# First product's opening contraction blocks issued as interleaved 64-row half matmuls over four PSUM banks

A Trainium2 kernel in raw Bass, reviewed for correctness before it was run.

## The reference

~~~python
import numpy as np
import jax
import jax.numpy as jnp
def _softmax(x, axis=-1):
    return jax.nn.softmax(x, axis=axis)
def _gelu(x):
    return jax.nn.gelu(x, approximate=True)
def _silu(x):
    return jax.nn.silu(x)
def _sigmoid(x):
    return jax.nn.sigmoid(x)
def _layernorm(x, axis=-1, eps=1e-05):
    m = jnp.mean(x, axis=axis, keepdims=True)
    v = jnp.var(x, axis=axis, keepdims=True)
    return (x - m) / jnp.sqrt(v + eps)
def _scatter_add(tgt, idx, src, axis=0):
    return tgt.at[idx].add(src)
def _segment_sum(src, seg, n):
    return jax.ops.segment_sum(src, seg, n)
kernel_name = 'mk_cond_resid_d2_seqx_r4_ffe75e'
def setup_inputs(seed: int=0):
    np.random.seed(seed)
    _w = jnp.asarray
    def _rec_inputs():
        import jax
        import jax.numpy as jnp
        _rk = jax.random.key(seed)
        x = -0.000125 + 0.9999 * jax.random.normal(jax.random.fold_in(_rk, 1), (8, 256, 1024), jnp.float32)
        _lenS = 256 - jax.random.randint(jax.random.fold_in(_rk, 7), (8,), 0, max(1, 256 // 4) + 1, jnp.int32)
        _lenS2 = 256 - jax.random.randint(jax.random.fold_in(_rk, 8), (8,), 0, max(1, 256 // 4) + 1, jnp.int32)
        itok_B_0_2 = jax.random.randint(jax.random.fold_in(_rk, 11), (8,), 0, 3, jnp.int32)
        itok_B_0_23 = jax.random.randint(jax.random.fold_in(_rk, 12), (8,), 0, 24, jnp.int32)
        return (x, itok_B_0_2, itok_B_0_23)
    x, itok_B_0_2, itok_B_0_23 = _rec_inputs()
    def _L0_cond_setup():
        import jax, jax.numpy as jnp
        import numpy as np
        B, S, D_IN, D_OUT = (4, 512, 1024, 1024)
        R, NUM_LABELERS = (32, 5)
        LORA_SCALING = 16 / 32
        key = jax.random.key(seed)
        k1, k2, k3, k4, k5 = jax.random.split(key, 5)
        x = jax.random.normal(k1, (B, S, D_IN), dtype=jnp.float32)
        labeler_index = jax.random.randint(k2, (B,), 0, NUM_LABELERS, dtype=jnp.int64)
        W = jax.random.normal(k3, (D_OUT, D_IN), dtype=jnp.float32) * 0.02
        lora_A = jax.random.normal(k4, (NUM_LABELERS, D_IN, R), dtype=jnp.float32) * 0.02
        lora_B_w = jax.random.normal(k5, (D_OUT, R), dtype=jnp.float32) * 0.02
        return {'x': x, 'labeler_index': labeler_index, 'W': W, 'lora_A': lora_A, 'lora_B_w': lora_B_w}
    _L0_cond_all = _L0_cond_setup()
    _L0_cond_in = {k: v for k, v in _L0_cond_all.items() if k in ('W', 'lora_A', 'lora_B_w')}
    del _L0_cond_all
    def _L1_cond_setup():
        import jax, jax.numpy as jnp
        import numpy as np
        R = 16
        ALPHA = 32
        SCALING = ALPHA / R
        SLOTS = 32
        IN_F = 1024
        OUT_F = 1024
        B, T = (8, 256)
        key = jax.random.key(seed)
        k1, k2, k3, k4, k5, k6 = jax.random.split(key, 6)
        x = jax.random.normal(k1, (B, T, IN_F), dtype=jnp.float32)
        adapter_mapping = jax.random.randint(k2, (B,), 0, SLOTS, dtype=jnp.int32)
        W = jax.random.normal(k3, (OUT_F, IN_F), dtype=jnp.float32) * 0.02
        b = jax.random.normal(k4, (OUT_F,), dtype=jnp.float32) * 0.02
        lora_As = jax.random.normal(k5, (SLOTS, IN_F, R), dtype=jnp.float32) * 0.02
        lora_Bs = jax.random.normal(k6, (SLOTS, R, OUT_F), dtype=jnp.float32) * 0.02
        return {'x': x, 'adapter_mapping': adapter_mapping, 'W': W, 'b': b, 'lora_As': lora_As, 'lora_Bs': lora_Bs}
    _L1_cond_all = _L1_cond_setup()
    _L1_cond_in = {k: v for k, v in _L1_cond_all.items() if k in ('W', 'b', 'lora_As', 'lora_Bs')}
    del _L1_cond_all
    return {'x': x, 'itok_B_0_2': itok_B_0_2, 'itok_B_0_23': itok_B_0_23, 'L0_cond_W': _L0_cond_in['W'], 'L0_cond_lora_A': _L0_cond_in['lora_A'], 'L0_cond_lora_B_w': _L0_cond_in['lora_B_w'], 'L1_cond_W': _L1_cond_in['W'], 'L1_cond_b': _L1_cond_in['b'], 'L1_cond_lora_As': _L1_cond_in['lora_As'], 'L1_cond_lora_Bs': _L1_cond_in['lora_Bs']}
def reference(x, itok_B_0_2, itok_B_0_23, L0_cond_W, L0_cond_lora_A, L0_cond_lora_B_w, L1_cond_W, L1_cond_b, L1_cond_lora_As, L1_cond_lora_Bs):
    import jax
    import jax.numpy as jnp
    def _L0_cond_ref(x, labeler_index, W, lora_A, lora_B_w):
        import jax, jax.numpy as jnp
        import numpy as np
        B, S, D_IN, D_OUT = (4, 512, 1024, 1024)
        R, NUM_LABELERS = (32, 5)
        LORA_SCALING = 16 / 32
        base = jnp.einsum('bsi,oi->bso', x, W)
        labelers_A = lora_A[labeler_index]
        low = jnp.einsum('bsi,bir->bsr', x, labelers_A)
        delta = jnp.einsum('bsr,or->bso', low, lora_B_w) * LORA_SCALING
        return base + delta
    def _L1_cond_ref(x, adapter_mapping, W, b, lora_As, lora_Bs):
        import jax, jax.numpy as jnp
        import numpy as np
        R = 16
        ALPHA = 32
        SCALING = ALPHA / R
        SLOTS = 32
        IN_F = 1024
        OUT_F = 1024
        B, T = (8, 256)
        base_out = jnp.einsum('bti,oi->bto', x, W) + b
        A = lora_As[adapter_mapping]
        Bm = lora_Bs[adapter_mapping]
        lora_h = jnp.einsum('bti,bir->btr', x, A)
        lora_out = jnp.einsum('btr,bro->bto', lora_h, Bm)
        return base_out + lora_out * SCALING
    x = x + _L0_cond_ref(x, itok_B_0_2, L0_cond_W, L0_cond_lora_A, L0_cond_lora_B_w)
    x = x + _L1_cond_ref(x, itok_B_0_23, L1_cond_W, L1_cond_b, L1_cond_lora_As, L1_cond_lora_Bs)
    return x
_drawn_inputs = setup_inputs
def setup_inputs(seed=0):
    import zlib
    import numpy as np
    out = dict(_drawn_inputs(seed))
    spreads = {}
    factors = {'L1_cond_b': 5.047}
    for name, (base, spread) in spreads.items():
        noise = np.random.default_rng([zlib.crc32(name.encode()), seed]).standard_normal(out[name].shape)
        drawn = base * np.exp(spread * noise) if base else spread * noise
        out[name] = jnp.asarray(drawn.astype(out[name].dtype))
    for name, factor in factors.items():
        out[name] = (out[name] * factor).astype(out[name].dtype)
    return out
~~~

## The kernel before

This version passed the check below.

Parts that the change does not touch are left out, as marked.

~~~python
import itertools
from contextlib import ExitStack
import concourse.bass as bass
from concourse import mybir
ACT = mybir.ActivationFunctionType
ALU = mybir.AluOpType
F32 = mybir.dt.float32
F32R = mybir.dt.float32r
T = 512
NK = 8
NO = 8
R = 32
NB = 8
NRAW = 2
LOAD_RATE = 300.0
SLOW = 1.08
WARM = 8
S0, S1 = 16.0 / 32.0, 32.0 / 16.0
PASSES = ((0, 0), (0, 1), (1, 0))
ORDER = (("A11", "B11"), ("A12", "B21"), ("S1", "T1"), ("S4", "B22"), ("S2", "T2"), ("S3", "T3"), ("A22", "T4"))
class Token:
    def __init__(self):
        self.sem = self.value = self.end = None
        self.due = 1e9
        self.made = False
class Job:
    def __init__(self, lane, waits, emit, token, took):
        self.lane, self.waits, self.emit, self.token, self.took = lane, waits, emit, token, took
        self.due = 1e9
        self.kb = self.lead = 0
class Plan:
    def __init__(self):
        self.jobs = []
    def put(self, lane, waits, emit, token, took):
        for t in waits:
            assert t.made
        token.made = True
        self.jobs.append(Job(lane, list(waits), emit, token, took))
    def rehearse(self, first_matmul):
        now = first_matmul
        for job in self.jobs:
            if job.lane == "pe":
                job.due = now
                now += job.took
        for job in reversed(self.jobs):
            if job.lane != "pe":
                job.due = min(job.due, job.token.due - job.took - job.kb / LOAD_RATE - job.lead)
            for t in job.waits:
                t.due = min(t.due, job.due)
        lanes = {n: [j for j in self.jobs if j.lane == n] for n in ("act", "dve", "pool", "sp")}
        tensor = [j for j in self.jobs if j.lane == "pe"]
        free = dict.fromkeys(list(lanes) + ["pe"], 0.0)
        free["pe"], queue, at_pe, loads = first_matmul, 2.2, 0, 0
        order = {n: [] for n in lanes}
        waiting = {n: list(j) for n, j in lanes.items()}
# ... lines 56 to 59 left out
        while at_pe < len(tensor) or any(waiting.values()):
# ... lines 61 to 68 left out
            if at_pe < len(tensor):
                r = ready(tensor[at_pe])
                if r is not None and (best is None or max(r, free["pe"]) <= best[0]):
                    best = (max(r, free["pe"]), "pe", tensor[at_pe])
            at, n, job = best
            free[n] = at + job.took * (SLOW if n in ("act", "dve") else 1.0)
            if n == "pe":
                at_pe += 1
                job.token.end = free[n] + 0.25
# ... lines 78 to 93 left out
def bass_blocks(nc, x, labels, w0, a0, b0, w1, bias, a1, b1, out):
    ctx = ExitStack()
    with ctx:
        def sb(name, shape, dt, where=None):
            return (where or ctx).enter_context(nc.sbuf_tensor(name, shape, dt))
        def sem(name):
            return ctx.enter_context(nc.semaphore(name))
# ... lines 101 to 118 left out
        keep = {n: sb("keep_" + n, [128, 4, 512], F32) for n in ("w", "s1", "s5")}
        ar = [[sb(f"ar{h}{j}", [128, 4, 4, 128], F32R) for j in "hl"] for h in range(2)]
        br = [sb(f"br{j}", [128, NB, 512], F32R) for j in "hl"]
        side = [sb(f"side{j}", [128, 2, 512], F32R) for j in "hl"]
# ... lines 123 to 135 left out
        ps = [ctx.enter_context(nc.psum_tensor(f"ps{i}", [128, 512], F32)) for i in range(8)]
# ... lines 137 to 143 left out
        counts, tokens, label = {}, {}, {}
        plan = Plan()
        def tk(*name):
            return tokens.setdefault(name, Token())
        def alias(name, other):
            tokens[name] = tk(*other)
        def act(waits, emit, token, took):
            plan.put("act", waits, emit, token, took)
        def dve(waits, emit, token, took):
            plan.put("dve", waits, emit, token, took)
        def pool(waits, emit, token, took):
            plan.put("pool", waits, emit, token, took)
        def transfer(waits, pairs, s, token, kb, numbers=(), top=0, count=1):
            def emit(eng):
# ... lines 158 to 160 left out
                for dst, src in pairs():
                    eng.dma_start(dst, src).then_inc(s, 16)
            plan.put("sp", list(waits) + ([tk("labels")] if numbers else []), emit, token, 0.45 * count)
            plan.jobs[-1].kb = kb
            counts[s] = counts.get(s, 0) + 16 * count
            token.sem, token.value = s, counts[s]
        bank_free = {}
        opened = set()
        def pe(out_ap, lhs, rhs, start, waits=(), name=None):
            n = 1
            for s in rhs.shape[1:]:
                n *= s
            plan.put("pe", waits, (out_ap, lhs, rhs, start), tk(*name) if name else Token(), max(n / 2400 + 0.0133, 0.107))
            plan.jobs[-1].named = bool(name)
        def take(bank):
            return bank_free.pop(bank, [])
# ... lines 177 to 188 left out
            dve([h], lambda e: e.tensor_tensor(lo, src, hi.bitcast(F32), ALU.subtract), l, 0.15 + 0.54 * wide)
        def same(name, ks):
            for k in ks[1:]:
                alias(name + (k,), name + (ks[0],))
            return tk(*name, ks[0])
        def split_a(n, ks):
            stage, name = n // 7, ORDER[n % 7][0]
            part = slice(ks[0], ks[-1] + 1)
            src = where[stage, name][:, part, :].rearrange("p k (o c) -> p o k c", o=4)
            spare = [] if n < 2 else [tk("ct", 0, 0)] if n == 2 else [tk("P", n - 2, 3)]
            hi, lo = (ar[n % 2][j][:, :, part, :] for j in range(2))
            split([tk("f", stage, name, k) for k in ks], spare, src, hi, lo, same(("A", 0, n), ks), same(("A", 1, n), ks), len(ks))
        def slot(n, k):
            return (4 * n + k) % NB
        def split_b(n, ks):
            stage, name = n // 7, ORDER[n % 7][1]
            src = where[stage, name][:, ks[0]:ks[-1] + 1, :]
            used = [4 * n + k - NB for k in ks]
            spare = [tk("Bk", m // 4, m % 4) for m in used if m >= 0]
            hi, lo = (br[j][:, slot(n, ks[0]):slot(n, ks[-1]) + 1, :] for j in range(2))
            split([tk("f", stage, name, k) for k in ks], spare, src, hi, lo, same(("B", 0, n), ks), same(("B", 1, n), ks), len(ks))
        def b_tile(n, k, j):
            return br[j][:, slot(n, k), :]
        PAIRS = ((0, 1), (2, 3))
        def split_operands(n, groups=PAIRS):
            for ks in groups:
                split_b(n, ks)
                split_a(n, ks)
        def combine(stage, name, one, other, op, place, spare, groups=PAIRS):
            where[stage, name] = place
            for ks in groups:
                part = slice(ks[0], ks[-1] + 1)
                ins = [where[stage, b][:, part, :] for b in (one, other)]
                dve([tk("f", stage, b, k) for b in (one, other) for k in ks] + [t for k in ks for t in spare(k)],
                    lambda e, part=part, ins=ins: e.tensor_tensor(place[:, part, :], ins[0], ins[1], op),
                    same(("f", stage, name), ks), 0.15 + 0.54 * len(ks))
        def side_tiles(stage, name, ks, spare):
            src = where[stage, name][:, ks[0]:ks[-1] + 1, :]
            hi, lo = (side[j][:, :, :] for j in range(2))
            split([tk("f", stage, name, k) for k in ks], spare, src, hi, lo, same(("side", 0, stage), ks), same(("side", 1, stage), ks), len(ks))
        def xbank(stage, i):
            return 4 * (stage % 2) + i
        def ybank(stage, i):
            return 4 - 4 * (stage % 2) + i
        def bank_of(n, i):
            stage, p = n // 7, n % 7
            if p in (0, 4, 5, 6):
                return xbank(stage, i)
            turn = ((0, 1, 1, 0) if p == 1 else (1, 0, 1, 0)) if stage == 0 else (1, 3, 1, 3) if p == 2 else (0, 1, 3, 2)
            return ybank(stage, turn[i])
        def step(n, i, k, end=None, passes=PASSES, cols=slice(0, 512), other=None, more=()):
            p, bank = n % 7, bank_of(n, i) if other is None else other
            fresh = p < 4 or other is not None
            for a, b in passes:
                begins = k == 0 and (a, b) == (0, 0)
                waits = [tk("A", a, n, k), tk("B", b, n, k)]
                if (n, k, a, b) == (0, 0, 0, 0):
                    waits = [tk("Ac", 0, 0), tk("B", 0, 0, 0), tk("Bc", 0, 0)] if i == 0 else waits
                if begins and (n, i) not in opened:
                    waits = (take(bank) if fresh else [tk("kept", n - 4 if p == 4 else n - 1, i)]) + waits
                    waits = waits + list(more)
                last_one = (a, b) == (1, 0)
                name = end if last_one and end else ("Bk", n, k) if last_one and i == 3 and n else None
                pe(ps[bank][:, cols], ar[n % 2][a][:, i, k, :], b_tile(n, k, b)[:, cols],
                   begins and fresh and (n, i) not in opened, waits, name)
        def tile(n, i, keep_it=False, since=0):
            for k in range(since, 4):
                step(n, i, k, ("P", n, i) if k == 3 else None)
            if i == 3:
                alias(("Bk", n, 3), ("P", n, 3))
            if keep_it:
                kept(n, i, tk("P", n, i))
        def store(stage, block, i, c, a, done, cols):
            transfer([done], lambda: [(out[2 * (stage - 1) + c, 4 * a + i][:, cols], keep[block][:, i, cols])], s_keep[block, i],
                     tk("stored", stage, block, i, c, a), 256)
        def kept(n, i, done, half=None):
            stage, p, bank = n // 7, n % 7, bank_of(n, i)
            cols = slice(0, 512) if half is None else slice(256 * half, 256 * half + 256)
            z = ps[bank][:, cols]
            token = tk("kept", n, i) if half is None else tk("kept", n, i, half)
            s1, s5, w = (where[b, stage][:, i, cols] for b in ("s1", "s5", "w"))
            def add(waits, dst, other, a):
                if stage == 0:
                    dve(waits, lambda e: e.tensor_tensor(dst, z, other, ALU.add), token, 0.72)
                else:
                    dve(waits + [tk("bias")], lambda e: e.scalar_tensor_tensor(
                        out=dst, in0=z, scalar=bias_t[:, 4 * a + i:4 * a + i + 1], in1=other, op0=ALU.add, op1=ALU.add), token, 0.76)
            def matrix(name):
                for s in (1, 2):
                    tokens["f", s, name, i] = token
            if p == 0:
                spare = {0: [], 1: small_done, 2: [tk("stored", 1, "s1", i, 0, 1)] if stage == 2 else []}[stage]
                act([done] + spare, lambda e: e.activation(s1, z, ACT.Copy), token, 0.65)
            elif p == 1:
                add([done, tk("kept", n - 1, i)], s1, s1, 0)
                bank_free[bank] = [token]
                if stage == 0:
                    matrix("A11")
                else:
                    store(stage, "s1", i, 0, 0, token, cols)
            elif p == 2:
                spare = {0: [], 1: small_done, 2: [tk("stored", 1, "s5", i, 1, 1)] if stage == 2 else []}[stage]
                act([done] + spare, lambda e: e.activation(s5, z, ACT.Copy), token, 0.65)
                bank_free[bank] = [token]
            elif p == 3:
                used = [tk("B", 1, n - 1, i), tk("f", stage, "T2", i)]
                dve([done, tk("kept", n - 1, i)] + used, lambda e: e.tensor_tensor(w, z, s5, ALU.add), token, 0.72)
                bank_free[bank] = [token]
            elif p == 4:
                add([done, tk("kept", n - 1, i)], w, w, 0)
                if stage == 0:
                    matrix("A21")
                else:
                    store(stage, "w", i, 1, 0, token, cols)
            elif p == 5:
                add([done] + ([tk("s5b", stage, i)] if stage else [tk("kept", n - 2, i)]), s5, s5, 1)
                if stage == 0:
                    matrix("A22")
                else:
                    store(stage, "s5", i, 1, 1, token, cols)
            else:
                if stage == 0:
                    act([done], lambda e: e.activation(mb["21"][:, i, :], z, ACT.Copy), token, 0.65)
                    matrix("A12")
                else:
                    act([done, tk("bias"), tk("stored", stage, "s1", i, 0, 0)], lambda e: e.activation(
                        s1, z, ACT.Identity, bias=bias_t[:, 4 + i:5 + i]), token, 0.7)
                    store(stage, "s1", i, 0, 1, token, cols)
                bank_free[bank] = [token]
        small_done = [tk("ctile", 0), tk("ctile", 1), tk("dn", 3), tk("sum", "d2")]
        where["s1", 0], where["s5", 0], where["w", 0] = mb["11"], mb["22"], mb["12"]
# ... lines 320 to 347 left out
        def load_w(name, k, due=1e9):
# ... lines 349 to 353 left out
            transfer([], lambda: [(wb[name][:, k, :], src)], s_tile[name, k], loaded, 256)
            plan.jobs[-1].due = due
            if diag and not (name in ("A11", "B11") and k == 0):
                block = wb[name][:, k, 128 * k:128 * k + 128]
# ... lines 358 to 366 left out
        def corner_rest(ap):
            return ap[:, 0:1, :], ap[:, 1:4, :], ap
        turn = itertools.count(-100)
        def read_label(i):
            def emit(eng):
                label[i] = eng.value_load(label_t[:, i:i + 1], min_val=0, max_val=31)
            plan.put("sp", [tk("labels")], emit, tk("label", i), 0.6)
            plan.jobs[-1].due = next(turn)
        for k in range(4):
            load_w("B11", k, next(turn))
            load_w("A11", k, next(turn))
            if k == 1:
                transfer([], lambda: [(label_t[:, :], labels)], s_lab, tk("labels"), 1)
                plan.jobs[-1].due = next(turn)
            if k:
                split_a(0, (k,))
                split_b(0, (k,))
        for name, hi, lo in (("B11", br[0][:, 0, :].rearrange("p (o c) -> p o c", o=4), br[1][:, 0, :].rearrange("p (o c) -> p o c", o=4)),
                             ("A11", ar[0][0][:, :, 0, :], ar[0][1][:, :, 0, :])):
            first_tile(name, corner_rest(wb[name][:, 0, :].rearrange("p (o c) -> p o c", o=4)), corner_rest(hi), lo)
        for i in range(8, 11):
            read_label(i)
        transfer([], lambda: [(b0raw[:, :, :].rearrange("p k r -> p (k r)"), b0[:, :])], s_b0, tk("b0"), 128)
        plan.jobs[-1].due = next(turn)
        act([tk("b0")], lambda e: e.activation(
            b0s[:, :, :, :], b0raw[:, :, :].unsqueeze(2).to_broadcast([128, NK, 4, R]), ACT.Copy), tk("b0h"), 1.1)
        dve([tk("b0h")], lambda e: e.tensor_tensor(
            b0s[:, :, 1, :], b0raw[:, :, :], b0s[:, :, 0, :].bitcast(F32), ALU.subtract), tk("b0l"), 0.45)
        for k in range(4):
            read_label(11 + k)
            load_w("B21", k, next(turn))
            load_w("A12", k, next(turn))
        read_label(15)
        transfer([], lambda: [(a1raw[:, s, :, :].rearrange("p k r -> p (k r)"),
                               a1[bass.ds(label[8 + s], 1)].rearrange("s p f -> (s p) f")) for s in range(8)],
                 s_a1, tk("a1"), 512, range(8, 16), 31, 8)
        def a1_part(h):
            return [a1s[j][:, 4 * h:4 * h + 4, :].rearrange("p k (s r) -> p s k r", s=8) for j in range(2)]
        for h in range(2):
            split([tk("a1")], [], a1raw[:, :, 4 * h:4 * h + 4, :], *a1_part(h), tk("a1", 0, h), tk("a1", 1, h))
        for k in range(4):
            split_a(1, (k,))
        for k in range(4):
            load_w("A21", k)
            load_w("A22", k)
            load_w("B12", k)
        for k in range(4):
            load_w("B22", k)
        def down(bank, n, h, start, end, more=()):
            for k in range(4):
                for j in range(2):
                    first = k == 0 and j == 0
                    name = end if (k, j) == (3, 1) else ("Bk", n, k) if n == 0 and j == 1 else None
                    pe(ps[bank][:, :], b0s[:, 4 * h + k, :, :].rearrange("p q r -> p (q r)"), b_tile(n, k, j), first and start,
                       (take(bank) if first and start else list(more) if first else []) + [tk("b0l"), tk("B", j, n, k)], name)
        def across(bank, h, moving, marks, start, ks, end):
            rows = 4 * (h > 0)
            for k, a, b in [(k, 0, b) for k in ks for b in range(2)] + [(k, 1, 0) for k in ks]:
                first = (k, a, b) == (0, 0, 0)
                pe(ps[bank][:, :], a1s[a][:, rows + k, :], moving(k, b), first and start,
                   (take(bank) if first and start else []) + [tk("a1", a, h)] + marks(k, b),
                   end if (k, a) == (ks[-1], 1) else None)
        def left_ring(n):
            return (lambda k, j: ar[n % 2][j][:, :, k, :]), (lambda k, j: [tk("A", j, n, k)])
        def rows_sum(bank, done, cols, dst, name, spare):
            act([done] + spare, lambda e: e.activation(dtmp[0][:, cols], ps[bank][R:2 * R, cols], ACT.Copy), tk("t", *name), 0.6)
            dve([tk("t", *name)], lambda e: e.tensor_tensor(dst, ps[bank][0:R, cols], dtmp[0][:, cols], ALU.add), tk("sum", *name), 0.7)
        def f_rows(src, dst, ready):
            for q in (0, 1, 3):
                act([ready], lambda e, q=q: e.activation(dst[q * R:(q + 1) * R, :], src, ACT.Copy, scale=S0 * S1), tk("frow", q), 0.3)
            dve([tk("frow", 0)], lambda e: e.scalar_tensor_tensor(
                out=dst[2 * R:3 * R, :], in0=src, scalar=S0 * S1, in1=dst[0:R, :].bitcast(F32), op0=ALU.mult, op1=ALU.subtract), tk("frow", 2), 0.3)
        def f_done():
            return [tk("frow", q) for q in range(4)]
        def d_rows(src, a, ready):
            cols = slice(512 * a, 512 * a + 512)
            for b in range(2):
                for g in range(2):
                    act([ready], lambda e, b=b, g=g: e.activation(stk[b][g * R:(g + 1) * R, cols], src, ACT.Copy, scale=S0),
                        tk("drow", b, g, a), 0.65)
            for r in range(4):
                part = slice(128 * r, 128 * r + 128)
                high = stk[0][0:R, 512 * a + 128 * r:512 * a + 128 * r + 128]
                dve([tk("drow", 0, 0, a)], lambda e, r=r, part=part, high=high: e.scalar_tensor_tensor(
                    out=dl4[r * R:(r + 1) * R, a, :], in0=src[:, part], scalar=S0, in1=high.bitcast(F32), op0=ALU.mult, op1=ALU.subtract),
                    tk("dl", r, a), 0.3)
        def d_done(a):
            return [tk("drow", b, g, a) for b in range(2) for g in range(2)] + [tk("dl", r, a) for r in range(4)]
        def ct_turn(bank, done, half):
            dve([done], lambda e: e.transpose(ct[half][:, :], ps[bank][:, :]), tk("blocks", half), 0.72)
            bank_free[bank] = [tk("blocks", half)]
            views = [ct[half][32 * c:32 * c + 32, :].rearrange("p (k q r) -> p k q r", k=4, q=4) for c in range(4)]
            transfer([tk("blocks", half)], lambda: [
                (ctile[32 * q:32 * q + 32, 4 * half:4 * half + 4, 32 * c:32 * c + 32], views[c][:, :, q, :])
                for c in range(4) for q in range(4)], s_ct[half], tk("ctile", half), 8, count=16)
        Y = [ybank(0, i) for i in range(4)]
        for k in range(3):
            for passes in [(one,) for one in PASSES] if k < 2 else [PASSES]:
                for i in range(4):
                    step(0, i, k, passes=passes)
        for i in range(4):
            step(0, i, 3, ("P", 0, i))
            kept(0, i, tk("P", 0, i))
        down(Y[3], 0, 0, True, ("dn", 0))
        alias(("Bk", 0, 3), ("dn", 0))
        for k in range(4):
            split_b(1, (k,))
        tile(1, 0, True)
        tile(1, 1, True)
        across(Y[2], 0, *left_ring(0), True, range(4), ("ct", 0, 0))
        for k in range(NK):
            pe(ps[Y[0]][:, 0:256], b0s[:, k, :, :].rearrange("p q r -> p (q r)"), a1hl[:, k, :, :].rearrange("p j c -> p (j c)"), k == 0,
               (take(Y[0]) if k == 0 else []) + [tk("b0l"), tk("a1", 0, k // 4), tk("a1", 1, k // 4)], ("fd",) if k == NK - 1 else None)
        rows_sum(Y[3], tk("dn", 0), slice(0, 512), dtmp[1][:, :], ("e",), [])
        rows_sum(Y[0], tk("fd"), slice(0, 256), ftmp[:, :], ("fhl",), [tk("sum", "e")])
        bank_free[Y[0]] = [tk("sum", "fhl")]
        dve([tk("sum", "fhl")], lambda e: e.tensor_tensor(ftmp[:, 0:128], ftmp[:, 0:128], ftmp[:, 128:256], ALU.add), tk("sum", "f"), 0.3)
        f_rows(ftmp[:, 0:128], fsrc, tk("sum", "f"))
        sum_s1(0)
        sum_t1(0)
        down(Y[3], 1, 1, False, ("dn", 1), [tk("sum", "e")])
        across(Y[2], 1, *left_ring(1), False, range(4), ("ct", 0, 1))
        rows_sum(Y[3], tk("dn", 1), slice(0, 512), dtmp[2][:, :], ("d", 0), [tk("sum", "e"), tk("sum", "fhl")])
        bank_free[Y[3]] = [tk("sum", "d", 0)]
        d_rows(dtmp[2][:, :], 0, tk("sum", "d", 0))
        ct_turn(Y[2], tk("ct", 0, 1), 0)
        gap = a1raw[:, :, 4:8, :]
        dve([tk("a1", 1, 0), tk("a1", 1, 1)], lambda e: e.tensor_tensor(gap, gap, a1raw[:, :, 0:4, :], ALU.subtract), tk("gap"), 0.72)
        split([tk("gap")], [tk("ct", 0, 1), tk("fd")], gap, *a1_part(1), tk("a1", 0, 2), tk("a1", 1, 2))
        tile(1, 2, True)
        tile(1, 3, True)
        split_operands(2)
        sum_s2_s4(0)
        side_tiles(0, "A22", (0, 1), [])
        tile(2, 0, True)
        tile(2, 1, True)
        across(Y[3], 0, *left_ring(2), True, range(4), ("ct", 1, 0))
        down(Y[2], 2, 0, True, ("dn", 2))
        tile(2, 2, True)
        def side_across(ks):
            across(Y[3], 2, lambda k, j: side[j][:, k % 2, :], lambda k, j: [tk("side", j, 0, k)], False, ks, ("sx", ks[-1]))
        side_across((0, 1))
        side_tiles(0, "A22", (2, 3), [tk("sx", 1)])
        tile(2, 3, True)
        sum_t2(0)
        split_operands(3)
        tile(3, 0, True)
        side_across((2, 3))
        ct_turn(Y[3], tk("sx", 3), 1)
        tile(3, 1, True)
        down(Y[2], 3, 1, False, ("dn", 3))
        rows_sum(Y[2], tk("dn", 3), slice(0, 512), dtmp[2][:, :], ("d2",), d_done(0) + [tk("sum", "d", 0)])
        bank_free[Y[2]] = [tk("sum", "d2")]
        dve([tk("sum", "d2")], lambda e: e.tensor_tensor(dtmp[2][:, :], dtmp[2][:, :], dtmp[1][:, :], ALU.add), tk("sum", "d", 1), 0.7)
        d_rows(dtmp[2][:, :], 1, tk("sum", "d", 1))
        tile(3, 2, True)
        tile(3, 3, True)
        sum_t3(0)
        sum_s3(0)
        sum_t4(0)
        took_by = {"B11": "B12", "B21": "B22", "B12": "B11", "B22": "B21"}
        def load_x(stage, name):
            old = took_by[name]
# ... lines 530 to 574 left out
        def load_b1(c, h, spare):
# ... lines 576 to 578 left out
            rest = raw[s][0:R, :].bitcast(F32R)
            rows = {row: (raw[s][0:R, :] if row == 80 else bh[:, :].bitcast(F32)) for row in (64, 80, 96, 112)}
            act([tk("raw", "b1", c, h)] + b1_free, lambda e, s=s: e.activation(bh[:, :], raw[s][0:R, :], ACT.Copy), tk("bh", c, h), 0.6)
            pool([tk("bh", c, h)], lambda e, s=s, rest=rest: e.tensor_tensor(
                rest, raw[s][0:R, :], bh[:, :].bitcast(F32), ALU.subtract), tk("bl", c, h), 1.2)
            cols = slice(512 * h, 512 * h + 512)
            transfer([tk("bl", c, h)] + spare, lambda rows=rows: [
                (stk[b][row:row + 16, cols].bitcast(F32), rows[row][16 * b:16 * b + 16, :])
                for b in range(2) for row in (64, 80, 96, 112)], s_bd[h], tk("bd", c, h), 8, count=8)
            plan.jobs[-1].lead = 2.5
            b1_free[:] = raw_free[s] = [tk("bd", c, h)]
        def low_a(c, bank, ks, moving, marks):
            for k in ks:
                for j in range(2):
                    for b in range(2):
                        first, end = (k, j, b) == (0, 0, 0), (k, j, b) == (NK - 1, 1, 1)
                        cols = slice(256 * b, 256 * b + 256)
                        ready = [tk(m, c) for m in ("ah", "al")] + [tk(m, c, s) for m in ("ach", "ac") for s in range(2)]
                        pe(ps[bank][:, cols], astk[:, b, k, :], moving(k, j)[:, cols], first,
                           (take(bank) + ready if first else []) + marks(k, j),
                           ("la", c) if end else ("lk", c, k) if (j, b) == (1, 1) else None)
        def low_rows(c, bank):
            us = pstk[c % 2][0]
            first, other = ps[bank][0:R, :], ps[bank][R:2 * R, :]
            spare = [tk("z", 1, "21" if c == 2 else "22", 3)] if c >= 2 else d_done(1) + f_done() + [tk("sum", "d", 1)]
            done = [tk("la", c)] + spare
# ... lines 605 to 609 left out
        def low_f(c, bank):
            us, mst = pstk[c % 2]
            for b in range(2):
                cols = slice(256 * b, 256 * b + 256)
                pe(ps[bank][:, cols], fstk[:, b, :], us[:, cols], False,
                   [tk("fc", c, 0), tk("fc", c, 1)] + [tk("u", q, c) for q in range(4)], ("lf", c) if b == 1 else None)
            done = [tk("lf", c)]
            act(done, lambda e: e.activation(mst[2 * R:3 * R, :], ps[bank][2 * R:3 * R, :], ACT.Copy), tk("m", 2, c), 0.6)
            dve(done, lambda e: e.tensor_tensor(mst[0:R, :], ps[bank][R:2 * R, :], us[R:2 * R, :].bitcast(F32), ALU.add), tk("m", 0, c), 0.7)
            dve([tk("m", 2, c), tk("mask")], lambda e: e.scalar_tensor_tensor(
                out=mst[3 * R:4 * R, :], in0=mst[2 * R:3 * R, :].bitcast(F32), scalar=mask[64:96, :], in1=ps[bank][3 * R:4 * R, :],
                op0=ALU.mult, op1=ALU.add), tk("m", 3, c), 0.7)
            for to, q, name in ((mst, 1, "m"), (us, 3, "uh")):
# ... lines 623 to 625 left out
        def low_d(stage, c, a, banks, start, after=()):
            chunk = 2 * (stage - 1) + c
            us, mst = pstk[c]
            for r, bank in enumerate(banks):
                rows = slice(r * R, (r + 1) * R)
                pe(ps[bank][:, :], dl4[rows, a, :], (mst if r == 1 else us)[rows, :], start[r],
                   (take(bank) if start[r] else []) + list(after) + [tk("dl", r, a), tk("m", 1, chunk) if r == 1 else tk("uh" if r == 3 else "u", r, chunk)])
                plan.jobs[-1].took = 0.19
        def low_b(stage, c, a, i, bank, name, after=()):
            o, chunk = 4 * a + i, 2 * (stage - 1) + c
            for b in range(2):
                cols = slice(256 * b, 256 * b + 256)
                ready = [tk("drow", b, g, a) for g in range(2)]
                pe(ps[bank][:, cols], stk[b][:, 128 * o:128 * (o + 1)], pstk[c][1][:, cols], False,
                   list(after) + ready + [tk("m", q, chunk) for q in range(4)] + [tk("bd", chunk, a)],
                   name if b else None)
        def x_ring(n, base):
            return (lambda k, j: b_tile(n, k - base, j)), (lambda k, j: [tk("B", j, n, k - base)])
        def x_side(stage):
            return (lambda k, j: side[j][:, k % 2, :]), (lambda k, j: [tk("side", j, stage, k)])
        last_halves = [slice(0, 256), slice(256, 512)]
        def last_sum():
            bank = xbank(2, 3)
            act([tk("z", 2, "21", 3), tk("bias"), tk("stored", 2, "s1", 3, 0, 0)], lambda e: e.activation(
                keep["s1"][:, 3, last_halves[1]], ps[bank][:, last_halves[1]], ACT.Identity, bias=bias_t[:, 7:8]), tk("last_sum"), 0.45)
        def last_tile(n, spare_bank):
            s1 = keep["s1"]
            for half, bank in enumerate((xbank(2, 3), spare_bank)):
                cols = last_halves[half]
                for k in range(4):
                    step(n, 3, k, ("P", n, 3, half) if k == 3 else None, cols=cols, other=spare_bank if half else None,
                         more=[tk("last_sum")])
            z = [ps[bank][:, cols] for bank, cols in zip((xbank(2, 3), spare_bank), last_halves)]
            act([tk("P", n, 3, 0), tk("last_sum")], lambda e: e.activation(
                s1[:, 3, last_halves[0]], z[0], ACT.Identity, bias=bias_t[:, 7:8]), tk("kept", n, 3, 0), 0.45)
            dve([tk("P", n, 3, 1), tk("last_sum")], lambda e: e.tensor_tensor(
                s1[:, 3, last_halves[1]], z[1], s1[:, 3, last_halves[1]], ALU.add), tk("kept", n, 3, 1), 0.45)
            for half in range(2):
                store(2, "s1", 3, 0, 1, tk("kept", n, 3, half), last_halves[half])
        def run_stage(stage):
            n, last = 7 * stage, stage == 2
# ... lines 667 to 685 left out
            tile(n + 1, 2)
            low_d(stage, 0, 0, [bank_of(n + 1, i) for i in range(4)], (False, False, False, True))
            opened.add((n + 1, 3))
            for two in PAIRS:
                if two == (2, 3):
                    tile(n + 1, 3)
                for i in two:
                    low_b(stage, 0, 0, i, bank_of(n + 1, i), ("z", stage, "11", i))
                    kept(n + 1, i, tk("z", stage, "11", i))
            load_b1(c1, 0, [tk("z", stage, "11", 3)])
# ... lines 696 to 718 left out
            tile(n + 3, 2)
            low_d(stage, 1, 0, [bank_of(n + 3, i) for i in range(4)], (False, False, False, True))
            opened.add((n + 3, 3))
            for two in PAIRS:
                if two == (2, 3):
                    tile(n + 3, 3)
                for i in two:
                    low_b(stage, 1, 0, i, bank_of(n + 3, i), ("z", stage, "12", i))
                    kept(n + 3, i, tk("z", stage, "12", i))
            split_operands(n + 4)
            tile(n + 4, 0, True)
            low_d(stage, 1, 1, (y[1], y[3], y[2], y[0]), (True, True, True, True))
            for i, bank in enumerate((y[1], y[3], y[2], y[0])):
                low_b(stage, 1, 1, i, bank, ("z", stage, "22", i))
                s5 = keep["s5"][:, i, :]
                dve([tk("z", stage, "22", i), tk("kept", n + 3, i)], lambda e, s5=s5, bank=bank: e.tensor_tensor(
                    s5, ps[bank][:, :], s5, ALU.add), tk("s5b", stage, i), 0.72)
                bank_free[bank] = [tk("s5b", stage, i)]
            load_b1(c0, 1, [tk("z", stage, "22", 3)])
# ... lines 738 to 752 left out
            for i in range(3 if last else 4):
                tile(n + 6, i)
                if i == (1 if last else 2):
                    low_d(stage, 0, 1, [xbank(stage, j) for j in range(4)], (False, False, False, False),
                          [tk("kept", n + 5, j) for j in range(4)])
                for j in (([], [0, 1], [2]) if last else ([], [], [0, 1, 2], [3]))[i]:
# ... lines 759 to 793 left out
        run_stage(2)
        order, tensor = plan.rehearse(4.55)
        for name, s in (("act", s_act), ("dve", s_dve), ("pool", s_pool)):
            for count, job in enumerate(order[name]):
# ... lines 798 to 809 left out
        with nc.Block() as block:
# ... lines 811 to 830 left out
            def _(eng):
                done = {}
                zeros = nc.const_aps.tensor_like(0.0, fstk[:, 0, :].bitcast(F32)).bitcast(F32R)
                for i in range(WARM):
                    ins = eng.matmul(ps[7][:, :], zeros, zeros.unsqueeze(1).to_broadcast([128, 4, 128]), start=True, stop=True)
                ins.then_inc(s_pe, 1)
                for job in tensor:
                    wait_all(eng, job.waits, done)
                    out_ap, lhs, rhs, first = job.emit
                    ins = eng.matmul(out_ap, lhs, rhs, start=first, stop=False, skip_group_check=True)
                    if job.named:
                        ins.then_inc(s_pe, 1)
def kernel(x, itok_B_0_2, itok_B_0_23, L0_cond_W, L0_cond_lora_A, L0_cond_lora_B_w,
# ... lines 844 to 863 left out
    }
    nc = bacc.Bacc("TRN2", target_bir_lowering=False, num_devices=1, dynamic_dma_scratch_size=1024)
    args = {n: nc.dram_tensor(f"in_{n}", a.shape, mybir.dt.from_np(a.dtype), kind="ExternalInput").ap()
            for n, a in arrays.items()}
    out = nc.dram_tensor("out_z", (4, NO, 128, T), F32, kind="ExternalOutput").ap()
# ... lines 869 to 873 left out
~~~

## The change

For blocks k = 1 and k = 2 of the first product, each 128-row matmul is replaced by two matmuls over 64 contraction rows, one on each row half of the TensorE array. The halves are interleaved so that neighbouring instructions use opposite row halves and different PSUM banks, which lets two run side by side. All three high/low passes still accumulate into the same four banks, and block k = 3 closes each group as before. The planner is told that a half costs 0.114 µs, so a pair costs about one full matmul.

~~~diff
--- before.py
+++ after.py
@@ -250,8 +250,15 @@
                 last_one = (a, b) == (1, 0)
                 name = end if last_one and end else ("Bk", n, k) if last_one and i == 3 and n else None
                 pe(ps[bank][:, cols], ar[n % 2][a][:, i, k, :], b_tile(n, k, b)[:, cols],
                    begins and fresh and (n, i) not in opened, waits, name)
+        def half_steps(n, k):
+            for a, b in PASSES:
+                for i, half in [(i, (i + turn) % 2) for turn in range(2) for i in ((0, 1, 2, 3) if turn == 0 else (1, 0, 3, 2))]:
+                    rows = slice(64 * half, 64 * half + 64)
+                    pe(ps[bank_of(n, i)][:, :], ar[n % 2][a][rows, i, k, :], b_tile(n, k, b)[rows, :], False,
+                       [tk("A", a, n, k), tk("B", b, n, k)])
+                    plan.jobs[-1].took = 0.114
         def tile(n, i, keep_it=False, since=0):
             for k in range(since, 4):
                 step(n, i, k, ("P", n, i) if k == 3 else None)
             if i == 3:
@@ -460,9 +467,12 @@
                 (ctile[32 * q:32 * q + 32, 4 * half:4 * half + 4, 32 * c:32 * c + 32], views[c][:, :, q, :])
                 for c in range(4) for q in range(4)], s_ct[half], tk("ctile", half), 8, count=16)
         Y = [ybank(0, i) for i in range(4)]
         for k in range(3):
-            for passes in [(one,) for one in PASSES] if k < 2 else [PASSES]:
+            if k:
+                half_steps(0, k)
+                continue
+            for passes in [(one,) for one in PASSES]:
                 for i in range(4):
                     step(0, i, k, passes=passes)
         for i in range(4):
             step(0, i, 3, ("P", 0, i))
~~~

## The check

The check is the build for the chip, then a run in the instruction-level simulator with its race detector on. The run must end, and the outputs must be finite and agree with the reference within bounds. The ways it can end:

A. it passes
B. a data race: two accesses to the same memory (SBUF, PSUM or DRAM) that nothing orders, a PSUM bank conflict among them
C. a semaphore race: a wait that different increments can meet, or an increment or clear that is not ordered with a wait and can change what the wait sees
D. deadlock or hang: instructions wait on each other for ever, whether the build finds the cycle, the simulator stops, or the run times out
E. NaN or inf turns up in an output or on the way
F. wrong values: finite, but they differ from the reference by more than the check allows
G. a read of memory that was never written or still holds another tile's data, or an access out of bounds
H. the build refuses the kernel: no space, an operand or instruction that the hardware rules do not allow, or a check of the builder such as low-precision accumulation
I. the chip stops the program with an error

## The review, before the run

**PSUM, two row tiles on one bank (highest risk).** The Trainium skill's PSUM page says that TensorE writes from different row tiles into one bank and quadrant at the same time collide. `half_steps` does accumulate both halves of each output into one bank, so the issue order must separate them.

Per pass, the (i, half) sequence is (0,0) (1,1) (2,0) (3,1) (1,0) (0,1) (3,0) (2,1), at positions 0 to 7. Halves strictly alternate, and pass boundaries keep that, since (2,1) is followed by (0,0).

- Within a pass, bank i = 0 is written at positions 0 and 5, i = 1 at 1 and 4, i = 2 at 2 and 7, and i = 3 at 3 and 6.
- Into the next pass, half-to-half changes on one bank have gaps 5→8, 4→9, 7→10 and 6→11.
- The smallest distance is 3.

Take the tight pair 1→4. Position 4 shares rows 0–63 with position 2, so it starts only after position 2 ends. The skill's TensorE page says matmuls start and end in program order, so position 2 cannot end before position 1. In slots of T ≈ 216 ns, position 1 runs in slot 0 and position 4 in slot 2. Pair 5→8 is the same case, with position 6 between them on rows 0–63. The wait that can stall sits on the first instruction of a pass, because all eight carry the same two tokens, so a stall shifts the whole pass together.

**Edges of the region.** The full-height matmul for i = 3, k = 0 covers all rows, so both halves queue behind it. The full-height `step(0, i, 3, ("P", 0, i))` covers both row groups and follows all the halves. `low_d` already mixes row tiles with full-height work in the passing version.

**Accumulation bits.** The start flag is set only in `step` for k = 0, pass (0,0), over all 128 partitions and 512 columns. Every half passes `False` and adds onto set bits. Both halves write M = 128, N = 512, the same footprint.

**Operands.** `ar[n % 2][a][rows, i, k, :]` is [64, 128] and `b_tile(n, k, b)[rows, :]` is [64, 512]. Both start at partition 0 or 64, so the contraction rows match. The F32R row-tile form is already used by `low_d` at 32 rows. Height 64 at offset 64 is an ordinary aligned tile.

**Waits.** Each half waits on `tk("A", a, n, k)` and `tk("B", b, n, k)`, the tokens `step` uses for k > 0. The special corner tokens concern only k = 0. `split_a(0, (k,))` and `split_b(0, (k,))` write all 128 partitions before signalling.

**Semaphore counts.** The halves are unnamed, so they add no `s_pe` increments. The replaced steps were unnamed too: `end` was None, and `("Bk", n, k)` needs nonzero n. `("P", 0, i)` and the `Bk` tokens of n = 0, made in `down`, are unchanged.

**Reuse of operand rings.** `split_a(2)` waits on `tk("ct", 0, 0)`, and reuse of the B slots waits on `Bk` of n = 0. Both come from full-height matmuls issued after every half.

**Planner.** The two blocks were 24 × 0.2266 = 5.44 µs and are now 48 × 0.114 = 5.47 µs. Low-part deadlines for k = 2 move slightly later, so the ACT or DVE order may change. The order still comes from a rehearsal that honours every token, so it cannot form a cycle. Buffer reuse in the shown code is ordered by tokens.

**Python scope.** `turn` inside the list is local to the comprehension, so neither `itertools.count` nor `bank_of` is disturbed. The `continue` skips the old path only for k = 1 and 2.

**Numerics.** All three passes and both halves of every product occur exactly once. Only the fp32 summation order changes.

**Least trusted place.** The two halves of one bank have no semaphore between them. Safety rests on program order and row overlap, so a detector that treats row groups as independent streams would report a race.

A 0.65, B 0.21, C 0.01, D 0.02, E 0.01, F 0.04, G 0.01, H 0.04, I 0.01

Forecast: A.

## The result

The version failed with a data race.

~~~text
PsumBankConflict: PSUM bank conflict (core 0): PE WRITE(ps1) and the earlier PE WRITE(ps1) both use PSUM bank 1, partitions 0-31, and nothing orders them: the earlier instruction is PE instruction #22 and engine PE is only synchronized with PE instructions through #0. PSUM collision: two Tensor Engine matmuls from different row tiles (stationary operands at SBUF partitions 64 and 0, tiling mode 64x128) write the same PSUM bank quadrant (partitions 0-127 and 0-127) without ordering. The PE array runs different row tiles of one tiling mode concurrently; on trn2 this is NRT error 1004 (PSUM_COLLISION) at 4 or more fp32 columns per matmul and silently wrong sums at 1-2 columns. Order the two with a semaphore wait, or put them on different banks. (neuron-cc's scheduler fences such pairs, in a pass concourse does not run; Tile serializes the accesses to each PSUM bank.)
Prior Instruction I-1654 :  PE Matmult out=[dt.float32@ps1_set:[[512, 128], [1, 512]]] in=[dt.float32r@brh_set+262656:[[4096, 64], [1, 512]], dt.float32r@ar0h_set+131712:[[2048, 64], [1, 128]]] start_tensor_calc=False stop_tensor_calc=False tile_size=(64, 128) tile_position=(64, 0) 
Current Instruction I-1657 :  PE Matmult out=[dt.float32@ps1_set:[[512, 128], [1, 512]]] in=[dt.float32r@brh_set+512:[[4096, 64], [1, 512]], dt.float32r@ar0h_set+640:[[2048, 64], [1, 128]]] start_tensor_calc=False stop_tensor_calc=False tile_size=(64, 128) tile_position=(0, 0) 
~~~

## The repair

A later version passed the same check. Against the failing version:

~~~diff
--- before.py
+++ after.py
@@ -245,25 +245,29 @@
                 if (n, k, a, b) == (0, 0, 0, 0):
                     waits = [tk("Ac", 0, 0), tk("B", 0, 0, 0), tk("Bc", 0, 0)] if i == 0 else waits
                 if begins and (n, i) not in opened:
                     waits = (take(bank) if fresh else [tk("kept", n - 4 if p == 4 else n - 1, i)]) + waits
                     waits = waits + list(more)
                 last_one = (a, b) == (1, 0)
                 name = end if last_one and end else ("Bk", n, k) if last_one and i == 3 and n else None
                 pe(ps[bank][:, cols], ar[n % 2][a][:, i, k, :], b_tile(n, k, b)[:, cols],
                    begins and fresh and (n, i) not in opened, waits, name)
-        def half_steps(n, k):
-            for a, b in PASSES:
-                for i, half in [(i, (i + turn) % 2) for turn in range(2) for i in ((0, 1, 2, 3) if turn == 0 else (1, 0, 3, 2))]:
+        def half_steps(n, ks):
+            ends = []
+            for swap in range(2):
+                for k, (a, b), i in itertools.product(ks, PASSES, range(4)):
+                    half = (i + swap) % 2
                     rows = slice(64 * half, 64 * half + 64)
+                    last = swap == 0 and (k, a, b) == (ks[-1], 1, 0)
                     pe(ps[bank_of(n, i)][:, :], ar[n % 2][a][rows, i, k, :], b_tile(n, k, b)[rows, :], False,
-                       [tk("A", a, n, k), tk("B", b, n, k)])
+                       [tk("A", a, n, k), tk("B", b, n, k)] + ends, ("half", n, i) if last else None)
                     plan.jobs[-1].took = 0.114
+                ends = [tk("half", n, i) for i in range(4)]
         def tile(n, i, keep_it=False, since=0):
             for k in range(since, 4):
                 step(n, i, k, ("P", n, i) if k == 3 else None)
             if i == 3:
                 alias(("Bk", n, 3), ("P", n, 3))
             if keep_it:
                 kept(n, i, tk("P", n, i))
         def store(stage, block, i, c, a, done, cols):
             transfer([done], lambda: [(out[2 * (stage - 1) + c, 4 * a + i][:, cols], keep[block][:, i, cols])], s_keep[block, i],
@@ -461,25 +465,23 @@
             return [tk("drow", b, g, a) for b in range(2) for g in range(2)] + [tk("dl", r, a) for r in range(4)]
         def ct_turn(bank, done, half):
             dve([done], lambda e: e.transpose(ct[half][:, :], ps[bank][:, :]), tk("blocks", half), 0.72)
             bank_free[bank] = [tk("blocks", half)]
             views = [ct[half][32 * c:32 * c + 32, :].rearrange("p (k q r) -> p k q r", k=4, q=4) for c in range(4)]
             transfer([tk("blocks", half)], lambda: [
                 (ctile[32 * q:32 * q + 32, 4 * half:4 * half + 4, 32 * c:32 * c + 32], views[c][:, :, q, :])
                 for c in range(4) for q in range(4)], s_ct[half], tk("ctile", half), 8, count=16)
         Y = [ybank(0, i) for i in range(4)]
-        for k in range(3):
-            if k:
-                half_steps(0, k)
-                continue
+        for k in range(2):
             for passes in [(one,) for one in PASSES]:
                 for i in range(4):
                     step(0, i, k, passes=passes)
+        half_steps(0, (2,))
         for i in range(4):
             step(0, i, 3, ("P", 0, i))
             kept(0, i, tk("P", 0, i))
         down(Y[3], 0, 0, True, ("dn", 0))
         alias(("Bk", 0, 3), ("dn", 0))
         for k in range(4):
             split_b(1, (k,))
         tile(1, 0, True)
         tile(1, 1, True)
~~~

## Which parts matter

Each of these was run through the same check:

- only the part of the repair at lines 470 to 473 (from `for k in range(3):`) of the failing version: gave wrong values ("output 0 (8, 256, 1024): relative error 5.238e-01 (under 2e-2 is asked for); farthest at (1, 162, 853): -4.669794082641602 for 3.398226737976074")
- only the part of the repair at lines 477 to 477 (from `for i in range(4):`) of the failing version: was refused by the build ("ValueError: Slice must be None, int, slice, DynSlice, or RuntimeValue /   line 880, in kernel: bass_blocks(nc, **args, out=out) /   line 477, in bass_blocks: half_steps(0, (2,))")
- the repair without its part at lines 254 to 261 (from `def half_steps(n, k):`) of the failing version: was refused by the build ("ValueError: Slice must be None, int, slice, DynSlice, or RuntimeValue /   line 877, in kernel: bass_blocks(nc, **args, out=out) /   line 474, in bass_blocks: half_steps(0, (2,))")
- the repair without its part at lines 477 to 477 (from `for i in range(4):`) of the failing version: gave wrong values ("output 0 (8, 256, 1024): relative error 5.238e-01 (under 2e-2 is asked for); farthest at (1, 162, 853): -4.669794082641602 for 3.398226737976074")

## Why

**The fault.** `half_steps` writes each of its four PSUM banks from two different row tiles of the PE array, and nothing but program order separates them. Each half is issued with only `[tk("A", a, n, k), tk("B", b, n, k)]` as waits. Those tokens come from the operand splits on other engines. The halves also get no name, so `if job.named:` never attaches an increment of `s_pe` to them. No later half can therefore wait for an earlier one.

**Which pair.** The operand offsets in the message identify it.

- The earlier matmul reads `ar0h_set+131712`. That is 64 × 2048 + 512 + 128: partition 64, i = 1, k = 1. Its moving operand is `brh_set+262656` = 64 × 4096 + 512: partition 64, slot 1.
- The later one reads `ar0h_set+640` and `brh_set+512`: the same i, k and slot, at partition 0.

Both belong to pass (0, 0) of the first `half_steps` call, k = 1. The order there is (0,0) (1,1) (2,0) (3,1) (1,0) (0,1) (3,0) (2,1). Position 1 writes bank 1 from rows 64–127 and position 4 writes it from rows 0–63. This is the first return to a bank with the other half, so it is the first pair reported. The names I-1654 and I-1657 are three apart, as the positions are.

Both outputs cover 128 partitions and 512 columns of `ps1`, so all four quadrants overlap. The checker finds PE synchronised with its own instructions only through #0, because no wait so far leads back to a later matmul.

**The repair.** The new `half_steps(n, ks)` makes `swap` the outermost loop. With `half = (i + swap) % 2`, the first round writes banks 0 and 2 only from rows 0–63, and banks 1 and 3 only from rows 64–127. The second round exchanges them.

The last matmul of each bank in the first round is named `("half", n, i)`, so it increments `s_pe` itself. Every matmul of the second round waits on `ends`, all four of those tokens. A bank changes row tile once per call, behind a wait for the completed earlier writer. That is a real ordering, not a silenced check.

**The other parts.** The changes to the k loop and the new call `half_steps(0, (2,))` fit the code to the new signature and move k = 1 back to full height. The runs of parts show that the three belong together, not that each cures the race.

- The loop change alone, and the repair without the new call, omit block k = 2 and give the same error of 5.238e-01.
- The new call with the old function passes a tuple as an index, and the build refuses it.

**Not settled.** No run of the new function kept k = 1 in halves. `half_steps(0, (1, 2))` with the new function would also put a wait at its only exchange; not run. Two separate calls for k = 1 and k = 2 would leave the exchange of halves between the calls with no wait on the PE; not run. The body of `wait_all` is left out, so how tokens become waits is not visible.

The passing version still has full-height matmuls directly before and after the halves on the same banks, without a wait between them on the PE. The check accepts that; the reported conflict concerns row tiles of one tiling mode.

## On a chip

The Trainium skill, page "PSUM — Partial Sum Buffer", says that row tiles of one tiling mode writing one bank and quadrant at the same time raise error 1004 at four or more fp32 columns, and that software must synchronise them; these matmuls write 512 columns. Whether these pairs, three or five instructions apart, would really overlap on a chip is not shown by any run, so the harm is a hazard that nothing rules out rather than an observed failure.

## The review in hindsight

The review found the exact pair, 1→4, and the exact cause: "The two halves of one bank have no semaphore between them." It even foresaw the report, "a detector that treats row groups as independent streams would report a race", gave B 0.21, and still chose A.

The step that went wrong is "so it starts only after position 2 ends". It was assumed that matmuls on the same rows run wholly one after the other. The skill's TensorE page says that the drain of one matmul overlaps the fill of the next, so starting is not held back until the end. The 216 ns slots then gave a likely timing, not an order.

The precedent cited for the edges does not reach this pair. "`low_d` already mixes row tiles with full-height work" is true, but each `low_d` call in view loops `for r, bank in enumerate(banks)` over four different banks. Within such a call no bank is written from a second row tile.

Reading the wait list and the missing name in `half_steps` was enough to see that no semaphore orders the halves. With a race detector in the check, the doubt should have decided the forecast.

## What to carry to other kernels

When a matmul is split over contraction rows, list for each PSUM bank which row tile writes it, and look for every change of tile on that bank. Each change between row tiles of one tiling mode in the same quadrants needs a wait or an explicit drain that shows the earlier matmul complete; distance in program order or an estimated time slot does not satisfy the check. Group the work so that each bank stays with one row tile as long as possible, and put a wait for each bank's last matmul at the exchange. A passing use of row tiles on separate banks is no precedent for two row tiles on one bank.
